# A change to a kernel

A Trainium2 kernel in raw Bass. Each change is traced through the code before it is run; then its result is given, and at the end why.

## The inputs

From the reference program:

~~~python
kernel_name = 'mk_sandwich_d2_jaxref_r4_eda5b8'
~~~

The reference program's inputs, by name, type and shape:

~~~text
L0_attn_x: float32 [8, 512, 256]
L0_attn_Wq: float32 [256, 1024]
L0_attn_Wk: float32 [256, 1024]
L0_attn_Wv: float32 [256, 1024]
L0_attn_Wo: float32 [1024, 256]
L0_attn_bo: float32 [256]
L0_ffn_weight: float32 [256, 256]
L0_ffn_disha: float32 [64, 256]
L1_attn_Wq: float32 [256, 256]
L1_attn_bq: float32 [256]
L1_attn_Wk: float32 [2, 256, 256]
L1_attn_bk: float32 [2, 256]
L1_attn_Wv: float32 [2, 256, 256]
L1_attn_bv: float32 [2, 256]
L1_attn_Wo: float32 [256, 256]
L1_attn_bo: float32 [256]
L1_attn_ln_g: float32 [256]
L1_attn_ln_b: float32 [256]
L1_ffn_wg: float32 [64, 256]
L1_ffn_shared_w1: float32 [1536, 256]
L1_ffn_shared_w2: float32 [256, 768]
L1_ffn_expert_w1: float32 [64, 1536, 256]
L1_ffn_expert_w2: float32 [64, 256, 768]
~~~

## The kernel

This version passes the check below. Parts that the changes do not touch are left out, as marked.

~~~python
from contextlib import ExitStack
import concourse.bass as bass
from concourse import mybir
from concourse.alu_op_type import AluOpType as ALU
ACT = mybir.ActivationFunctionType
AX = mybir.AxisListType.X
F32, BF16, U32 = mybir.dt.float32, mybir.dt.bfloat16, mybir.dt.uint32
P = 128
B, N, D = 8, 512, 256
T = N // P
C = D // P
H, DH = 16, 64
HP = H // 2
INNER = H * DH
L1H = 16
L1N = 1024
KS = 2
NE, TOPK, FFN, CAP = 64, 8, 768, 160
FC = FFN // P
# ... lines 20 to 26 stand in the diff
MASKED = 1e33
# ... lines 28 to 34 stand in the diff
def at(i, per, n):
    reg, k = i
    return k * per + n if reg is None else reg * per + (k * per + n)
def index(i):
    reg, k = i
    return k if reg is None else reg + k
def bass_sandwich(nc, x, wq, wk, wv, wo, bo, ffn_w, ffn_d, l1_wq, l1_wqT, l1_bq, l1_wk, l1_bk, l1_wv, l1_bv,
                  l1_wo, l1_bo, ln_g, ln_b, wgT, sw, ew, out):
    disp = nc.dram_tensor("disp", [SLOTS, ROW], F32).ap()
    acc = nc.dram_tensor("acc", [B * N + CAP, D], F32).ap()
    x3_d = nc.dram_tensor("x3_d", [B, P, T * D], F32).ap()
    hT_d = nc.dram_tensor("hT_d", [B, P, C * N], F32).ap()
    x_v = x.rearrange("b (t p) d -> b p t d", p=P)
    acc_v = acc[0:B * N].rearrange("(b t p) d -> b p t d", b=B, p=P)
    out_v = out.rearrange("b (t p) d -> b p t d", p=P)
    ctx = ExitStack()
    with ctx:
        def sb(name, shape, dt=F32):
            return ctx.enter_context(nc.sbuf_tensor(name, shape, dt))
        def sem(name):
            return ctx.enter_context(nc.semaphore(name))
        bank = [ctx.enter_context(nc.psum_tensor(f"bank{i}", [P, 512], F32)) for i in range(8)]
# ... lines 57 to 63 left out
        big_w = sb("big_w", [P, 2 * EWC])
        wq_s, wk_s, wv_s = (big_w[:, j * C * INNER:(j + 1) * C * INNER].rearrange("p (c f) -> p c f", c=C)
                            for j in range(3))
        wo_s = big_w[:, 3 * C * INNER:3 * C * INNER + HP * D].rearrange("p (h d) -> p h d", h=HP)
# ... lines 68 to 71 left out
        a_k = sb("a_k", [P, KS, C, D])
# ... lines 73 to 84 left out
        xs = sb("xs", [P, T, D])
        xa = sb("xa", [P, T, D])
# ... lines 87 to 89 left out
        v_s = sb("v_s", [P, T, INNER])
# ... lines 91 to 101 left out
        x1 = sb("x1", [P, T, D])
        x2 = sb("x2", [P, T, D])
        stats_a, stats_p = (sb(f"stats{i}", [P, T, 6]) for i in range(2))
        mv_a, mv_p = (sb(f"mv{i}", [P, T, 2]) for i in range(2))
        vare_a, vare_p = (sb(f"vare{i}", [P, T]) for i in range(2))
        rstd_a, rstd_p = (sb(f"rstd{i}", [P, T]) for i in range(2))
        newton_a, newton_p = (sb(f"newton{i}", [P, T]) for i in range(2))
        gram = sb("gram", [P, C, D + 4])
        ssum_b = sb("ssum_b", [P, C, P])
        t1 = sb("t1", [P, KS, C, D])
# ... lines 112 to 116 left out
        hT = sb("hT", [P, C, N])
# ... lines 118 to 132 left out
        slot = sb("slot", [P, T, TOPK], U32)
# ... lines 134 to 137 left out
        token_e, token_e2 = sb("token_e", [P, 2], U32), sb("token_e2", [CAPR, 2], U32)
        ew_s = big_w[:].rearrange("p (s f) -> p s f", s=2)
        pT_f = pT[:].rearrange("p a n -> p (a n)")
        sil = pT_f[:, 0:1024].rearrange("p (s n) -> p s n", s=2)
        act_e = pT_f[:, 1024:1024 + FC * CAP].rearrange("p (f n) -> p f n", f=FC)
        xbT = pT_f[:, 2048:2048 + C * CAP].rearrange("p (c n) -> p c n", c=C)
        eo = gram[:].rearrange("p c d -> p (c d)")[:, 0:C * CAP].rearrange("p (c n) -> p c n", c=C)
        xT_f, xTp_f = (x_[:].rearrange("p c n -> p (c n)") for x_ in (xT, xTp))
        xb = xT_f[:, 0:2 * ROW].rearrange("p (s d) -> p s d", s=2)
        xb2 = xTp_f[0:CAPR, 0:2 * ROW].rearrange("p (s d) -> p s d", s=2)
        ebo = qT[:, 1].rearrange("p (s d) -> p s d", s=2)
        ebo2 = qT[0:CAPR, 0].rearrange("p (s d) -> p s d", s=2)
        def chunks(x_):
# ... lines 151 to 160 stand in the diff
        ident_made, scales_made, setup_dve, setup_pe, ready = (
            sem("ident_made"), sem("scales_made"), sem("setup_dve"), sem("setup_pe"), sem("ready"))
        xs_loaded, xs_used, x1_loaded, x1_used = sem("xs_loaded"), sem("xs_used"), sem("x1_loaded"), sem("x1_used")
        att_order, x_normed, x_transposed, xT_ready = (
            sem("att_order"), sem("x_normed"), sem("x_transposed"), sem("xT_ready"))
        v_psum, v_ready = sem("v_psum"), sem("v_ready")
        q_psum, q_ready, k_psum, k_ready = sem("q_psum"), sem("q_ready"), sem("k_psum"), sem("k_ready")
        scores, biased, max_ready, exped = sem("scores"), sem("biased"), sem("max_ready"), sem("exped")
        rsum_ready, probs = sem("rsum_ready"), sem("probs")
        pT_psum, pT_ready, oT_psum, oT_ready = sem("pT_psum"), sem("pT_ready"), sem("oT_psum"), sem("oT_ready")
        wo_psum = sem("wo_psum")
        post_order, normed, transposed, xTp_ready, rows_psum = (
            sem("post_order"), sem("normed"), sem("transposed"), sem("xTp_ready"), sem("rows_psum"))
        gram_psum, gram_ready, ssum_ready = sem("gram_psum"), sem("gram_ready"), sem("ssum_ready")
        t1_psum, t1_ready, state_psum, sbd_ready = sem("t1_psum"), sem("t1_ready"), sem("state_psum"), sem("sbd_ready")
        mix_psum, mix_ready, bqs_ready = sem("mix_psum"), sem("mix_ready"), sem("bqs_ready")
        x3_ready, batch_stores, stored = sem("x3_ready"), sem("batch_stores"), sem("stored")
        logits_psum, lmax_ready, lexp_ready = sem("logits_psum"), sem("lmax_ready"), sem("lexp_ready")
        sel_ready, rank_psum, ranks_read, key8_ready, slot_ready = (
            sem("sel_ready"), sem("rank_psum"), sem("ranks_read"), sem("key8_ready"), sem("slot_ready"))
        dispatched, rows_sent = sem("dispatched"), sem("rows_sent")
        w1_loaded, w2_loaded = ([sem(f"{x_}{i}") for i in range(2)] for x_ in ("w1_loaded", "w2_loaded"))
        xb_loaded = [sem(f"xb_loaded{i}") for i in range(2)]
        xb_psum, xbT_ready, h_psum, sil_ready, act_ready = (
            sem("xb_psum"), sem("xbT_ready"), sem("h_psum"), sem("sil_ready"), sem("act_ready"))
        eo_psum, eo_ready, ebo_psum, tags_ready, ebo_ready, added, ebo_free = (
            sem("eo_psum"), sem("eo_ready"), sem("ebo_psum"), sem("tags_ready"), sem("ebo_ready"), sem("added"),
# ... lines 188 to 200 stand in the diff
        ROWS = 6
        POINTS = 2 * HP + 2
        PA, PB = 6, 7
        V_BANKS = 3, 4
        S_BANKS = 0, 1, 3
        T_BANKS = 4, 5, 2
        V_FIRST = 6
# ... lines 208 to 214 stand in the diff
        S_UNITS = [[(3, 0)], [(2, 0), (0, 3 * P)], [(1, 0)]]
        P_AT = {3: 0, 2: 512, 0: 896, 1: 1024}
        T_UNITS = [[(0, 0)], [(1, 0), (3, 384)], [(2, 0)]]
# ... lines 218 to 223 stand in the diff
        N_MADE = 18
        @block.sync
        def _(sp):
            col = "(c p) f -> p c f"
            sp.dma_start(xs[:], x_v[0]).then_inc(xs_loaded, 16)
            for dst, src in ((wv_s, wv), (wq_s, wq), (wk_s, wk)):
                sp.dma_start(dst, src.rearrange(col, p=P)).then_inc(att_loaded, 16)
            sp.dma_start(x1[:], x_v[0]).then_inc(x1_loaded, 16)
# ... lines 232 to 236 left out
            for k in range(KS):
                loads += [(a_k[:, k], l1_wk[k].rearrange(col, p=P)), (a_v[:, k], l1_wv[k].rearrange(col, p=P)),
                          (bv_b[:, k], l1_bv[k].partition_broadcast(P))]
            for dst, src in loads:
                sp.dma_start(dst, src).then_inc(post_loaded, 16)
            with nc.allow_non_contiguous_dma(reason="short bias columns"):
                for dst, src in ((bq_c, l1_bq), (lng_c, ln_g), (lnb_c, ln_b)):
                    sp.dma_start(dst[:], src.rearrange("(c p) -> p c", p=P)).then_inc(post_loaded, 16)
# ... lines 245 to 248 left out
            for rows, t in ((slots_v[0:P], 0), (slots_v[P:CAP], 1)):
                n = rows.shape[0]
                src = send[0:n, t:t + 1, :].to_broadcast([n, NE, ROW])
                sp.dma_start(rows, src).then_inc(zeros_made, 16)
            for b in range(EARLY, B):
                sp.dma_start(acc_v[b], y[:]).then_inc(zeros_made, 16)
            for rows in (acc[B * N:B * N + P], acc[B * N + P:]):
                sp.dma_start(rows, y[0:rows.shape[0], 0, :]).then_inc(zeros_made, 16)
            sp.sem_inc(stored, 1)
            def load_xs(a):
                sp.wait_ge(xs_used, at(a, 1, 0))
                sp.dma_start(xs[:], x_v[index(a)]).then_inc(xs_loaded, 16)
            def batch_out(p):
                sp.wait_ge(x3_ready, at(p, 1, 1))
                sp.dma_start(x3_d[index(p)], x2[:].rearrange("p t d -> p (t d)")).then_inc(batch_stores, 16)
                sp.wait_ge(xTp_ready, at(p, C * ROUNDS, C * ROUNDS))
                sp.dma_start(hT_d[index(p)], hT[:].rearrange("p c n -> p (c n)")).then_inc(batch_stores, 16)
                sp.wait_ge(batch_stores, at(p, 32, 32))
                sp.sem_inc(stored, 1)
            def iteration(a, p, following):
                sp.wait_ge(x1_used, at(p, 1, 1))
                sp.dma_start(x1[:], x_v[index(a)]).then_inc(x1_loaded, 16)
                if following is not None:
                    load_xs(following)
                batch_out(p)
            load_xs((None, 1))
            with sp.Fori(0, B - 2) as b:
# ... lines 276 to 282 stand in the diff
                sp.dma_start(ew_s[:, s, W1C:EWC], ew[e][:, W1C:EWC]).then_inc(w2_loaded[s], 16)
            sp.wait_ge(k_psum, HP * B)
            load_early(0)
            sp.wait_ge(x_transposed, C * B)
            load_early(1)
            sp.wait_ge(xs_used, B)
            load_early(2)
            sp.wait_ge(pT_psum, 3 * H * B)
            sp.dma_start(sw_s, sw).then_inc(sw_loaded, 16)
            sp.wait_ge(wo_psum, 2 * B)
            load_early(3)
# ... lines 294 to 303 stand in the diff
            disp_e = disp.rearrange("(e c) d -> e c d", c=CAP)
# ... lines 305 to 316 stand in the diff
                    load_rows(2 * j + (s + 2), s)
                    sp.wait_ge(h_psum, at((2 * j, s), 4, 4))
# ... lines 319 to 355 stand in the diff
            g.memset(ident[:], 0.0).then_inc(ident_made, 1)
            pool.wait_ge(ident_made, 1)
            g.affine_select(out=ident[:], in_=ident[:], compare_op=ALU.not_equal, fill=1.0, base=0,
                            pattern=[[-1, P]], channel_multiplier=1).then_inc(ident_made, 1)
# ... lines 360 to 376 left out
            g.iota(send[:, :, D + NE], pattern=[[P, T]], base=B * N, channel_multiplier=1,
# ... lines 378 to 390 left out
            pool.sem_inc(slot_ready, 1)
            def normalise(a, n):
                pool.wait_ge(exped, at(a, H * T, (n + 1) * T))
                pool.wait_ge(rsum_ready, at(a, H, n + 1))
                for t in range(T):
                    pr = prob[:, n % 4, P_AT[t]:P_AT[t] + COLS[t]]
                    i = g.tensor_tensor(pr, pr, rsum[:, n, t:t + 1].to_broadcast([P, COLS[t]]), ALU.mult)
# ... lines 398 to 402 left out
            def sent(r):
                pool.wait_ge(dispatched, at(r, 16 * T * TOPK, 16 * T * TOPK))
                pool.sem_inc(rows_sent, 1)
            def slots_wait(r):
                pool.wait_ge(slot_ready, at(r, 1, 1))
                pool.sem_inc(pool_passed, 1)
# ... lines 409 to 412 left out
            with pool.Fori(0, B - 1) as b:
# ... lines 414 to 419 left out
                    if n == SENDERS:
                        sent((b, 0))
            for r in range(B - 1, B + 1):
                slots_wait((None, r))
# ... lines 424 to 430 stand in the diff
                    e = (2 * j, s)
                    pool.wait_ge(ebo_ready, at(e, 2, 2))
                    pool.sem_inc(pool_passed, 1)
                    for src, idx in ((ebo[:, s], token_e), (ebo2[:, s], token_e2)):
                        g.indirect_dma_start(out=acc, out_offset=bass.IndirectOffsetOnAxis(ap=idx[:, s:s + 1], axis=0),
                                             in_=src, in_offset=None, bounds_check=B * N + CAP - 1,
# ... lines 437 to 442 stand in the diff
            def a_copy(dst, src):
                return a.activation(dst, src, ACT.Copy)
            def q_evac(i, hp):
                act.wait_ge(q_psum, at(i, HP, hp + 1))
                a.activation(qT[:, hp % 2], bank[2][:], ACT.Copy, scale=qscale[:, hp:hp + 1]).then_inc(q_ready, 1)
            def enter(i):
                for c in range(C):
                    act.wait_ge(x_transposed, at(i, C, c + 1))
                    a_copy(xT[:, c], bank[4 + c][:]).then_inc(xT_ready, 1)
                q_evac(i, 0)
                v_evac(i, range(V_FIRST))
            def v_evac(i, units):
                for u in units:
                    act.wait_ge(v_psum, at(i, 2 * T, u + 1))
                    a_copy(v_s[:, u // 2, (u % 2) * 512:(u % 2 + 1) * 512],
                           bank[V_BANKS[u % 2]][:]).then_inc(v_ready, 1)
            def exps(i, n):
# ... lines 460 to 462 left out
                for t in (3, 2, 0, 1):
                    at_t = slice(P_AT[t], P_AT[t] + COLS[t])
                    a.activation(prob[:, n % 4, at_t], prob[:, n % 4, at_t], ACT.Exp, bias=negmax[:, n, t:t + 1],
                                 scale=slope(n), accum_out=psumm[:, n, t:t + 1]).then_inc(exped, 1)
            def probs_out(i, n):
                for u in range(3):
                    m = 3 * n + u
                    act.wait_ge(pT_psum, at(i, 3 * H, m + 1))
                    a_copy(pT[:, n % 2, T_BASE[u]:T_BASE[u] + T_COLS[u]],
# ... lines 472 to 478 left out
            def o_evac(i, hp):
                act.wait_ge(oT_psum, at(i, HP, hp + 1))
                a_copy(oT[:, hp], bank[3][:]).then_inc(oT_ready, 1)
            def xT_evac(p, r, dst):
                for c in range(C):
                    act.wait_ge(transposed, at(p, C * ROUNDS, r * C + c + 1))
                    a_copy(dst[:, c], bank[PA + c][:]).then_inc(xTp_ready, 1)
            def post(p, point):
# ... lines 487 to 490 left out
                elif point == 4:
                    for c in range(C):
                        act.wait_ge(gram_psum, at(p, C, c + 1))
                        a_copy(gram[:, c, 0:D + 1], bank[PA + c][:, 0:D + 1]).then_inc(gram_ready, 1)
# ... lines 495 to 498 left out
                elif point == 8:
                    act.wait_ge(mix_psum, at(p, 1, 1))
                    a_copy(mix[:].rearrange("p c d -> p (c d)"), bank[PA][:]).then_inc(mix_ready, 1)
                elif point == 10:
                    xT_evac(p, R_L1O, xTp)
                elif point == 15:
                    act.wait_ge(stored, at(p, 1, 1))
                    xT_evac(p, R_MOE, hT)
# ... lines 507 to 525 left out
            with act.Fori(0, B - 1) as b:
# ... lines 527 to 536 left out
            def shared_silu(i, f):
                act.wait_ge(sh_psum, at(i, 2 * FC, 2 * f + 1))
                if f >= 2:
                    act.wait_ge(sact_ready, at(i, FC, f - 1))
                a.activation(sil[:, f % 2], bank[2 * (f % 2)][:], ACT.Silu).then_inc(ssil_ready, 1)
            for point in range(POINTS):
                if point:
                    post((None, B - 1), point)
                for i, f in UNITS[point]:
# ... lines 546 to 554 stand in the diff
            def silu(e, half):
                act.wait_ge(h_psum, at(e, 4, 2 * half + 1))
                a.activation(sil[:, half, 0:3 * CAP], bank[2 * half][:, 0:3 * CAP], ACT.Silu).then_inc(sil_ready, 1)
            def rows_back(e, s):
# ... lines 559 to 566 left out
            with act.Fori(0, NE // 2 - 1) as j:
                for s in range(2):
                    silu((2 * j, s + 1), 0)
                    rows_back((2 * j, s), s)
                    silu((2 * j, s + 1), 1)
            silu((None, NE - 1), 0)
# ... lines 573 to 607 stand in the diff
                rsqrt(did, in_order, vare, rstd, newton)
            def x_norm(i):
                count = [0]
                def did(ins):
                    count[0] += 1
                    return ins.then_inc(att_order, 1)
                def in_order():
                    dve.wait_ge(att_order, at(i, ATT_STEPS, count[0]))
# ... lines 616 to 618 left out
                moments(did, in_order, lambda t: xs[:, t, :], stats_a, mv_a, vare_a, rstd_a, newton_a)
                for t in range(T):
                    v.tensor_scalar(xa[:, t], xs[:, t, :], mv_a[:, t, 0:1], rstd_a[:, t:t + 1], ALU.subtract,
                                    ALU.mult).then_inc(x_normed, 1)
                dve.wait_ge(x_normed, at(i, T, T))
                dve.sem_inc(xs_used, 1)
                assert count[0] == ATT_STEPS, count[0]
# ... lines 626 to 629 left out
            def bias_and_max(i, n):
                if n >= 4:
                    dve.wait_ge(pT_psum, at(i, 3 * H, 3 * (n - 3)))
                for u, unit in enumerate(S_UNITS):
                    dve.wait_ge(scores, at(i, 3 * H, 3 * n + u + 1))
                    fixed()
                    for t, col in unit:
                        v.tensor_tensor_reduce(
                            out=prob[:, n % 4, P_AT[t]:P_AT[t] + COLS[t]],
                            in0=bank[S_BANKS[u]][:, col:col + COLS[t]], in1=dist[:, N - COLS[t]:N],
                            scale=1.0, scalar=LOWEST, op0=ALU.subtract, op1=ALU.max,
                            accum_out=rawmax[:, n, t:t + 1]).then_inc(biased, 1)
                dve.wait_ge(biased, at(i, H * T, (n + 1) * T))
                v.tensor_scalar(negmax[:, n], rawmax[:, n], -slope(n), None, ALU.mult).then_inc(max_ready, 1)
# ... lines 644 to 655 left out
            def post(p, point):
                def did(ins):
                    count[0] += 1
                    return ins.then_inc(post_order, 1)
                def in_order():
                    dve.wait_ge(post_order, at(p, POST_STEPS, count[0]))
                def norm(dst, src, signal=None):
                    moments(did, in_order, src, stats_p, mv_p, vare_p, rstd_p, newton_p)
                    scale(dst, src, signal)
                def scale(dst, src, signal=None):
                    for t in range(T):
                        ins = v.tensor_scalar(dst(t), src(t), mv_p[:, t, 0:1], rstd_p[:, t:t + 1], ALU.subtract,
                                              ALU.mult)
# ... lines 669 to 678 left out
                def rows(t):
                    return bank[PA + t // 2][:, (t % 2) * D:(t % 2 + 1) * D]
                def whole(x_):
                    return x_[:].rearrange("p t d -> p (t d)")
                def add_bias(j, bias):
                    return did(v.tensor_tensor(y[:, 2 * j:2 * j + 2],
                                               bank[PA + j][:].rearrange("p (t d) -> p t d", d=D),
                                               bias[:].rearrange("p (a d) -> p a d", a=1).to_broadcast([P, 2, D]),
                                               ALU.add))
                def per_tile(x_, n):
                    return x_[:].rearrange("p (t a) -> p t a", a=1).to_broadcast([P, T, n])
                if point == 0:
# ... lines 691 to 697 left out
                    did(v.tensor_tensor(whole(x1), whole(x1), whole(y), ALU.add))
                    in_order()
                    norm(xn_t, lambda t: x1[:, t, :], normed)
                elif point == 1:
                    dve.wait_ge(rows_psum, at(p, ROWS, 2))
                    norm(y_t, rows)
                elif point == 2:
                    dve.wait_ge(stored, at(p, 1, 1))
                    v.tensor_tensor(whole(x2), whole(x1), whole(y), ALU.add).then_inc(x1_used, 1)
# ... lines 707 to 712 left out
                elif point in (5, 6):
# ... lines 714 to 716 left out
                    for m in range(C):
                        v.scalar_tensor_tensor(out=t1[:, k, m], in0=bv_b[:, k], scalar=gram[:, m, D:D + 1],
                                               in1=bank[PA][:, m * D:(m + 1) * D], op0=ALU.mult,
                                               op1=ALU.add).then_inc(t1_ready, 1)
                    v.scalar_tensor_tensor(out=u_b[:, k], in0=bv_b[:, k], scalar=float(N), in1=bank[PB][:, 0:D],
                                           op0=ALU.mult, op1=ALU.add).then_inc(t1_ready, 1)
                elif point == 7:
# ... lines 724 to 735 left out
                    v.tensor_tensor(sbd[:], st[:, 0], st[:, 1], ALU.mult).then_inc(sbd_ready, 1)
# ... lines 737 to 753 left out
                elif point == 13:
                    v.tensor_tensor(whole(x2), whole(x2), whole(y), ALU.add).then_inc(x3_ready, 1)
# ... lines 756 to 761 left out
                elif point == 16:
# ... lines 763 to 766 left out
                    v.tensor_scalar(nlmax[:], nlmax[:], -1.0, None, ALU.mult).then_inc(lmax_ready, 1)
# ... lines 768 to 792 left out
                elif point == 17:
                    dve.wait_ge(rank_psum, at(p, 1, 1))
                    rank = bank[PB][:, T * NE:2 * T * NE].rearrange("p (t e) -> p t e", e=NE)
                    v.scalar_tensor_tensor(out=valid[:], in0=rank, scalar=float(CAP), in1=sel[:],
                                           op0=ALU.is_lt, op1=ALU.mult).then_inc(ranks_read, 1)
                    v.tensor_tensor(key[:], ebase[:].rearrange("p (a e) -> p a e", a=1).to_broadcast([P, T, NE]), rank,
                                    ALU.subtract).then_inc(ranks_read, 1)
                    did(v.tensor_reduce(cum_add[:], sel[:].rearrange("p t e -> p e t"), AX, ALU.add))
                    dve.wait_ge(ranks_read, at(p, 2, 2))
                    did(v.tensor_tensor(key[:], key[:], valid[:], ALU.mult))
                    in_order()
                    did(v.tensor_tensor(cum[:], cum[:], cum_add[:], ALU.add))
# ... lines 805 to 809 left out
                    v.tensor_scalar(slot[:], key8[:], -1.0, float(SLOTS), ALU.mult, ALU.add).then_inc(slot_ready, 1)
                    assert count[0] == POST_STEPS, count[0]
# ... lines 812 to 830 left out
            for c in range(C):
                setup(v.tensor_tensor(weff[:, c], weff[:, c], disha2[:], ALU.add))
                diag = slice(c * P, (c + 1) * P)
                setup(v.tensor_tensor(a_qT[:, c, diag], a_qT[:, c, diag], ident[:], ALU.add))
                setup(v.tensor_scalar(l1wo_s[:, c], l1wo_raw[:, c], lng_c[:, c:c + 1], None, ALU.mult))
                for k in range(KS):
                    setup(v.tensor_tensor(a_k[:, k, c, diag], a_k[:, k, c, diag], ident[:], ALU.add))
                    setup(v.tensor_tensor(a_v[:, k, c, diag], a_v[:, k, c, diag], ident[:], ALU.add))
            dve.wait_ge(setup_pe, 2 * C + 1)
            setup(v.tensor_tensor(l1bo_b[:], l1bo_b[:], bank[3][:, 0:D], ALU.add))
            dve.wait_ge(setup_dve, made[0])
            dve.wait_ge(zeros_made, 16 * N_ZEROS)
            dve.sem_inc(ready, 1)
# ... lines 844 to 858 left out
            with dve.Fori(0, B - 2) as b:
                iteration((b, 1), (b, 0), (b, 2))
            iteration((None, B - 1), (None, B - 2), None)
            def gate(i, f):
                dve.wait_ge(ssil_ready, at(i, FC, f + 1))
                dve.wait_ge(sh_psum, at(i, 2 * FC, 2 * f + 2))
                v.tensor_tensor(act_s[:, f], sil[:, f % 2], bank[2 * (f % 2) + 1][:], ALU.mult).then_inc(sact_ready, 1)
            for point in range(POINTS):
                post((None, B - 1), point)
                post((None, B - 1), point + 0.5)
                for i, f in UNITS[point]:
                    if f < FC:
                        gate((None, i), f)
# ... lines 872 to 874 left out
            def tags(e, s):
                dve.wait_ge(ebo_free, at(e, 1, 1))
                for dst, src in ((token_e, xb), (token_e2, xb2)):
                    v.tensor_copy(dst[:, s:s + 1], src[:, s, D + NE:ROW]).then_inc(tags_ready, 1)
                for dst, src in ((gate_e, xb), (gate_e2, xb2)):
                    v.tensor_copy(dst[:, s:s + 1], src[:, s, bass.ds(index((e[0], e[1] + D)), 1)]
                                  ).then_inc(tags_ready, 1)
            def expert(e, s, last=False):
                for half in range(2):
                    dve.wait_ge(sil_ready, at(e, 2, half + 1))
                    dve.wait_ge(h_psum, at(e, 4, 2 * half + 2))
                    v.tensor_tensor(act_e[:, 3 * half:3 * half + 3].rearrange("p f n -> p (f n)"),
                                    sil[:, half, 0:3 * CAP], bank[2 * half + 1][:, 0:3 * CAP],
                                    ALU.mult).then_inc(act_ready, 1)
# ... lines 889 to 895 left out
            rows_in((None, 0))
            tags((None, 0), 0)
            with dve.Fori(0, NE // 2 - 1) as j:
                for s in range(2):
# ... lines 900 to 951 stand in the diff
            def enter(i):
                pe.wait_ge(x_normed, at(i, T, T))
                for c in range(C):
                    for t in range(T):
                        ins = nc.tensor.transpose(bank[4 + c][:, t * P:(t + 1) * P], xa[:, t, c * P:(c + 1) * P],
# ... lines 957 to 988 left out
            def head_scores(i, n):
                hp, s = n // 2, n % 2
                for u, unit in enumerate(S_UNITS):
# ... lines 992 to 1010 left out
            def pair_transposes(i, hp):
                if hp == 0:
                    pe.wait_ge(v_ready, at(i, 2 * T, 2 * T))
                for s in range(2):
                    pe.wait_ge(probs, at(i, H, 2 * hp + s + 1))
                    for u, unit in enumerate(T_UNITS):
# ... lines 1017 to 1027 left out
            def pair_values(i, hp):
# ... lines 1029 to 1032 left out
                order = [(u, j) for u, unit in enumerate(T_UNITS) for j, _ in unit]
                for u, j in order:
                    pe.wait_ge(pT_ready, at(i, 3 * H, 6 * hp + 4 + u))
                    for s in range(2):
                        ins = mm(bank[3][s * DH:(s + 1) * DH, j * P:N],
                                 v_s[:, j, (2 * hp + s) * DH:(2 * hp + s + 1) * DH],
# ... lines 1039 to 1041 left out
            def rows_out(lhs, rhs, chunks, signal, tiles=range(T)):
                for t in tiles:
                    for c in range(chunks):
                        ins = mm(bank[PA + t // 2][:, (t % 2) * D:(t % 2 + 1) * D], lhs[:, c, t * P:(t + 1) * P],
                                 rhs(c), start=(c == 0), stop=(c == chunks - 1), skip_group_check=True)
                    if t % 2:
                        ins.then_inc(signal, 1)
            def leave(tiles):
                rows_out(oT, lambda c: wo_s[:, c], HP, wo_psum, tiles)
# ... lines 1051 to 1059 left out
            def post(p, point):
# ... lines 1061 to 1087 left out
                elif point == 7:
                    pe.wait_ge(t1_ready, at(p, 3 * KS, 3 * KS))
                    for k in range(KS):
                        for h in range(C):
                            for m in range(C):
                                ins = mm(bank[PA][:, (k * C + h) * P:(k * C + h + 1) * P],
                                         a_k[:, k, m, h * P:(h + 1) * P], t1[:, k, m, h * P:(h + 1) * P],
# ... lines 1095 to 1116 left out
                elif point == 16:
                    xT_wait(p, R_MOE)
                    for t in range(T):
                        for c in range(C):
                            ins = mm(bank[PB][:, t * NE:(t + 1) * NE], hT[:, c, t * P:(t + 1) * P], wg_s[:, c],
# ... lines 1122 to 1149 left out
            with pe.Fori(0, B - 1) as b:
# ... lines 1151 to 1169 left out
            sw2 = sw_s[:, W1C:EWC].rearrange("p (f d) -> p f d", f=FC)
            def shared_hidden(i, f, rows):
                if f >= 2:
                    pe.wait_ge(sact_ready, at(i, FC, f - 1))
                for part in (1, 0):
                    for c in range(C):
                        ins = mm(bank[2 * (f % 2) + 1 - part][:],
                                 sw1[:, c, (part * FC + f) * P:(part * FC + f + 1) * P], rows[:, c],
                                 start=(c == 0), stop=(c == C - 1))
                    ins.then_inc(sh_psum, 1)
            def shared_out(i, first_bank):
                pe.wait_ge(sact_ready, at(i, FC, FC))
                for t in range(T):
                    for f in range(FC):
                        ins = mm(bank[first_bank + t // 2][:, (t % 2) * D:(t % 2 + 1) * D],
                                 act_s[:, f, t * P:(t + 1) * P], sw2[:, f], start=(f == 0), stop=(f == FC - 1),
                                 skip_group_check=True)
                    if t % 2:
                        ins.then_inc(sout_psum, 1)
            pe.wait_ge(sw_loaded, 16)
            for point in range(POINTS):
                if point:
# ... lines 1192 to 1200 stand in the diff
                        shared_out((None, i), 4)
                if point == 0:
                    post((None, B - 1), point)
            def rows_in(e, s, j):
# ... lines 1205 to 1216 left out
            def expert(e, s, j, first=False, last=False):
                w1 = ew_s[:, s, 0:W1C].rearrange("p (c f) -> p c f", c=C)
                w2 = ew_s[:, s, W1C:EWC].rearrange("p (f d) -> p f d", f=FC)
                pe.wait_ge(w1_loaded[s], j * 16 + 16)
                pe.wait_ge(xbT_ready, at(e, 1, 1))
                for half in range(2):
                    for part in (1, 0):
                        for q in range(3):
                            f = part * FC + 3 * half + q
                            for c in range(C):
                                i = mm(bank[2 * half + 1 - part][:, q * CAP:(q + 1) * CAP], w1[:, c, f * P:(f + 1) * P],
# ... lines 1228 to 1234 left out
                for half in range(2):
                    pe.wait_ge(act_ready, at(e, 2, half + 1))
                    for c in range(C):
                        for f in range(3 * half, 3 * half + 3):
                            i = mm(bank[(4, 7)[c]][:, 0:CAP],
                                   w2[:, f, c * P:(c + 1) * P], act_e[:, f], start=(f == 0), stop=(f == FC - 1),
                                   skip_group_check=True)
                i.then_inc(eo_psum, 1)
            rows_in((None, 0), 0, 0)
            expert((None, 0), 0, 0, first=True)
            with pe.Fori(0, NE // 2 - 1) as j:
                expert((2 * j, 1), 1, j)
# ... lines 1247 to 1260 stand in the diff
    lead = w1.shape[:-2]
    a = np.swapaxes(w1, -1, -2).reshape(*lead, C, P, 2 * FFN)
    b = np.swapaxes(w2, -1, -2).reshape(*lead, FC, P, D)
    a = np.swapaxes(a, -3, -2).reshape(*lead, P, W1C)
    b = np.swapaxes(b, -3, -2).reshape(*lead, P, FC * D)
    return np.concatenate([a, b], axis=-1)
def kernel(**inputs):
# ... lines 1268 to 1282 left out
    out = nc.dram_tensor("out", [B, N, D], F32, kind="ExternalOutput").ap()
# ... lines 1284 to 1286 left out
~~~

## The check

Each version is built for the chip and then run in the instruction-level simulator with its race detector on. The run must end, and the outputs must be finite and agree with the reference within bounds. A version can fail by a data race, a semaphore race, a deadlock, NaN or inf, wrong values, a read of memory that it has not written, or a refusal by the build. The simulator fills memory that was never written with NaN and refuses most reads of bytes that still belong to an earlier tile. The race detector takes semaphore waits and drains, with what follows from them, as order. Queue order serves between TensorE's matmuls and transposes, except in the row-tile case below; on another engine it does not order a compute instruction's write after an earlier compute instruction's read, whatever the distance. It also counts as data races, when nothing orders them, two engines on one PSUM bank and 32-partition quadrant, reads included; two matmuls from different row tiles of one tiling mode into one bank and quadrant; and two Pool instructions in which different Q7 cores both read or both write the same 16 partitions, the cores being counted from each operand's start partition. A wait on an engine's compute instruction covers its earlier compute instructions. Most reads of SBUF or PSUM bytes last written under another tensor's name are refused, padding included.

## Change 1, to the kernel above

~~~diff
--- before.py
+++ after.py
@@ -20,7 +20,7 @@
 CAPR = CAP - P
 SLOTS = NE * CAP
 ROW = D + NE + 1
-EARLY = 4
+EARLY = 5
 LATE = B - EARLY
 EPS_LN = 1e-5
 EPS_F32 = 2.0 ** -23
@@ -28,7 +28,7 @@
 LOWEST = -3e38
 W1C = 2 * FFN * C
 EWC = W1C + FC * D
-ATT_STEPS, POST_STEPS, F_STEPS = 19, 179, (23, 25)
+ATT_STEPS, POST_STEPS = 19, 179
 RSQRT_GUESS = float(0x5F3759DF)
 def slope(h):
     return 1.0 / (2.0 ** (8.0 / H)) ** (h + 1)
@@ -151,10 +151,12 @@
             return x_[:].rearrange("p t d -> p (t d)").rearrange("p (c n) -> p c n", c=C)
         sw_s = prob[:].rearrange("p a n -> p (a n)")[:, 0:EWC]
         hT_early = [xT[:], chunks(xa), chunks(xs), oT[:, FC:HP]]
-        hT_late = [hT[:], chunks(xa)]
-        shared_rows = v_s[:].rearrange("p t f -> p (t f)").rearrange("p (b t d) -> p b t d", b=EARLY, d=D)
-        acc_f, x3_f = (shared_rows[:, 0], shared_rows[:, 1]), (x1[:], xs[:])
-        out_f = (x2[:], shared_rows[:, 2])
+        hT_late = [hT[:], chunks(xa), chunks(y)]
+        RB = len(hT_early)
+        shared_rows = v_s[:].rearrange("p t f -> p (t f)").rearrange("p (b t d) -> p b t d", b=RB, d=D)
+        acc_f = big_w[:, 0:B * T * D].rearrange("p (b t d) -> p b t d", b=B, d=D)
+        x3_f = [shared_rows[:, i] for i in range(RB)] + [
+            x1[:], xs[:], a_k[:].rearrange("p k c d -> p (k c) d"), x2[:]]
         act_s = oT[:, 0:FC]
         att_loaded, post_loaded, setup_made, zeros_made = (
             sem("att_loaded"), sem("post_loaded"), sem("setup_made"), sem("zeros_made"))
@@ -188,13 +190,13 @@
             sem("ebo_free"))
         sw_loaded = sem("sw_loaded")
         early_loaded, early_ready, early_stored = (
-            [sem(f"early_loaded{i}") for i in range(EARLY)], sem("early_ready"), sem("early_stored"))
-        late_loaded = [sem(f"late_loaded{i}") for i in range(2)]
+            [sem(f"early_loaded{i}") for i in range(RB)], sem("early_ready"),
+            [sem(f"early_stored{i}") for i in range(RB)])
+        late_loaded = [sem(f"late_loaded{i}") for i in range(LATE)]
         sh_psum, ssil_ready, sact_ready, sout_psum, sout_free = (
             sem("sh_psum"), sem("ssil_ready"), sem("sact_ready"), sem("sout_psum"), sem("sout_free"))
-        sums_loaded, f_order, f_made, out_stored, out_free = (
-            [sem(f"{x_}{i}") for i in ("_early", "_late")]
-            for x_ in ("sums_loaded", "f_order", "f_made", "out_stored", "out_free"))
+        sums_loaded = [sem(f"sums_loaded{i}") for i in range(B)]
+        f_order, f_scaled, f_made, out_stored = sem("f_order"), sem("f_scaled"), sem("f_made"), sem("out_stored")
         passed, pool_passed = sem("passed"), sem("pool_passed")
         ROUNDS = 4
         R_FFN, R_L1, R_L1O, R_MOE = range(ROUNDS)
@@ -208,7 +210,7 @@
         BEHIND = 3, 15
         X_NORM_AT = 6
         steps = [(i, f) for i in range(EARLY) for f in range(FC + 1)]
-        taken = [2, 2, 3, 1, 1, 1, 1, 1, 1, 2, 1, 2, 0, 1, 1, 0, 0]
+        taken = [4, 2, 3, 1, 1, 1, 1, 1, 1, 2, 1, 2, 0, 1, 1, 0, 1]
         taken.append(len(steps) - sum(taken))
         UNITS = [steps[sum(taken[:n]):sum(taken[:n + 1])] for n in range(POINTS)]
         COLS = [(t + 1) * P for t in range(T)]
@@ -218,6 +220,9 @@
         T_AT = {0: 0, 1: 512, 3: 896, 2: 1024}
         T_BASE = [0, 512, 1024]
         T_COLS = [512, 512, 256]
+        OUT_AFTER = 2
+        FINISH_ORDER = [0, EARLY, 1, 2, EARLY + 1, 3, 4]
+        HALVES = (0, 2), (2, 4)
         block = ctx.enter_context(nc.Block())
         N_POST = 12 + 4 * KS
         N_ZEROS = 2 + LATE + 2
@@ -276,7 +281,8 @@
                 iteration((b, 1), (b, 0), (b, 2))
             iteration((None, B - 1), (None, B - 2), None)
             def load_early(n):
-                sp.dma_start(hT_early[n], hT_d[n].rearrange("p (c n) -> p c n", c=C)).then_inc(early_loaded[n], 16)
+                sp.dma_start(hT_early[n % RB], hT_d[n].rearrange("p (c n) -> p c n", c=C)
+                             ).then_inc(early_loaded[n % RB], 16)
             def load_w1(e, s):
                 sp.dma_start(ew_s[:, s, 0:W1C], ew[e][:, 0:W1C]).then_inc(w1_loaded[s], 16)
             def load_w2(e, s):
@@ -294,10 +300,15 @@
             for e in range(2):
                 load_w1(e, e)
                 load_w2(e, e)
-            for i in range(EARLY):
+            sp.wait_ge(sh_psum, 2 * FC)
+            load_early(RB)
+            for i in range(RB):
                 sp.wait_ge(early_ready, 2 * i + 2)
-                sp.dma_start(acc_v[i], shared_rows[:, i]).then_inc(early_stored, 16)
-            batch_out((None, B - 1))
+                sp.dma_start(acc_v[i], shared_rows[:, i]).then_inc(early_stored[i], 16)
+                if i == OUT_AFTER:
+                    batch_out((None, B - 1))
+            sp.wait_ge(early_ready, 2 * EARLY)
+            sp.dma_start(acc_v[RB], shared_rows[:, 0]).then_inc(early_stored[0], 16)
             def load_rows(e, s):
                 sp.dma_start(xb[:, s], disp_e[e][0:P]).then_inc(xb_loaded[s], 16)
                 sp.dma_start(xb2[:, s], disp_e[e][P:CAP]).then_inc(xb_loaded[s], 16)
@@ -305,12 +316,9 @@
             sp.wait_ge(rows_sent, B + 1)
             for e in range(2):
                 load_rows(e, e)
-            def load_late(n, s):
-                r_, k = n
-                sp.dma_start(hT_late[s], hT_d[index((r_, k + EARLY))].rearrange("p (c n) -> p c n", c=C)
-                             ).then_inc(late_loaded[s], 16)
-            for s in range(2):
-                load_late((None, s), s)
+            for n in range(LATE):
+                sp.dma_start(hT_late[n], hT_d[n + EARLY].rearrange("p (c n) -> p c n", c=C)
+                             ).then_inc(late_loaded[n], 16)
             with sp.Fori(0, NE // 2 - 1) as j:
                 for s in range(2):
                     sp.wait_ge(tags_ready, at((2 * j, s), 4, 4))
@@ -319,37 +327,21 @@
                     load_w1(2 * j + (s + 2), s)
                     sp.wait_ge(eo_psum, at((2 * j, s), 1, 1))
                     load_w2(2 * j + (s + 2), s)
-            def load_sums(i, late):
-                r_, k = i
-                b = index((r_, k + late * EARLY))
-                sp.dma_start(acc_f[late], acc_v[b]).then_inc(sums_loaded[late], 16)
-                sp.dma_start(x3_f[late], x3_d[b].rearrange("p (t d) -> p t d", d=D)).then_inc(sums_loaded[late], 16)
-            def store_out(i, late):
-                r_, k = i
-                sp.wait_ge(f_made[late], at(i, 1, 1))
-                sp.dma_start(out_v[index((r_, k + late * EARLY))], out_f[late]).then_inc(out_stored[late], 16)
-            def next_sums(i, late):
-                store_out(i, late)
-                load_sums((i[0], i[1] + 1), late)
-                sp.wait_ge(out_stored[late], at(i, 16, 16))
-                sp.sem_inc(out_free[late], 1)
+            def store_out(b, tiles):
+                t0, t1 = tiles
+                sp.dma_start(out_v[b][:, t0:t1], acc_f[:, b, t0:t1]).then_inc(out_stored, 16)
             sp.wait_ge(ebo_free, NE + 2)
-            for late in range(2):
-                load_sums((None, 0), late)
-                sp.sem_inc(out_free[late], 1)
-            with sp.Fori(0, LATE // 2 - 1) as j:
-                for s in range(2):
-                    n = (2 * j, s)
-                    sp.wait_ge(sh_psum, at((2 * j, s + EARLY), 2 * FC, 2 * FC))
-                    load_late((2 * j, s + 2), s)
-                    for late in range(2):
-                        next_sums(n, late)
-            for late in range(2):
-                next_sums((None, LATE - 2), late)
-            for late in range(2):
-                store_out((None, LATE - 1), late)
-            for late in range(2):
-                sp.wait_ge(out_stored[late], 16 * LATE)
+            for b in FINISH_ORDER + [B - 1]:
+                sp.dma_start(acc_f[:, b], acc_v[b]).then_inc(sums_loaded[b], 16)
+                if b < B - 1:
+                    sp.dma_start(x3_f[b], x3_d[b].rearrange("p (t d) -> p t d", d=D)).then_inc(sums_loaded[b], 16)
+            for n, b in enumerate(FINISH_ORDER):
+                sp.wait_ge(f_made, n + 1)
+                store_out(b, (0, T))
+            for n, tiles in enumerate(HALVES):
+                sp.wait_ge(f_made, len(FINISH_ORDER) + n + 1)
+                store_out(B - 1, tiles)
+            sp.wait_ge(out_stored, 16 * (len(FINISH_ORDER) + len(HALVES)))
         @block.gpsimd
         def _(pool):
             g = nc.gpsimd
@@ -424,7 +416,8 @@
                 for j in range(T * TOPK):
                     send_rows(j // TOPK, j % TOPK)
                 sent((None, r))
-            pool.wait_ge(early_stored, 16 * EARLY)
+            for i in range(RB):
+                pool.wait_ge(early_stored[i], 32 if i == 0 else 16)
             pool.sem_inc(ebo_free, 2)
             with pool.Fori(0, NE // 2) as j:
                 for s in range(2):
@@ -437,6 +430,10 @@
                                              compute_op=ALU.add).then_inc(added, 16)
                     pool.wait_ge(added, at(e, 32, 32))
                     pool.sem_inc(ebo_free, 1)
+            for n, b in enumerate(FINISH_ORDER):
+                pool.wait_ge(f_scaled, (n + 1) * T)
+                pool.wait_ge(sums_loaded[b], 32)
+                g.tensor_tensor(acc_f[:, b], acc_f[:, b], x3_f[b], ALU.add).then_inc(f_made, 1)
         @block.scalar
         def _(act):
             a = nc.scalar
@@ -546,9 +543,11 @@
                     if f < FC:
                         shared_silu((None, i), f)
                     else:
+                        if i == RB:
+                            act.wait_ge(early_stored[0], 16)
                         for j in range(2):
                             act.wait_ge(sout_psum, 2 * i + j + 1)
-                            a_copy(shared_rows[:, i, 2 * j:2 * j + 2].rearrange("p t d -> p (t d)"),
+                            a_copy(shared_rows[:, i % RB, 2 * j:2 * j + 2].rearrange("p t d -> p (t d)"),
                                    bank[4 + j][:]).then_inc(early_ready, 1)
                 if point == 0:
                     post((None, B - 1), point)
@@ -573,35 +572,35 @@
             rows_back((None, NE - 2), 0)
             silu((None, NE - 1), 1)
             rows_back((None, NE - 1), 1)
-            with act.Fori(0, LATE) as n:
+            for n in range(LATE):
                 for f in range(FC):
-                    shared_silu((n, EARLY), f)
+                    shared_silu((None, n + EARLY), f)
         @block.vector
         def _(dve):
             v = nc.vector
             def fixed():
                 dve.sem_inc(passed, 1)
-            def means(did, in_order, src, stats, mv, vare):
-                for t in range(T):
+            def means(did, in_order, src, stats, mv, vare, tiles=(0, T)):
+                t0, t1 = tiles
+                for t in range(t0, t1):
                     did(v.bn_stats(stats[:, t, :], src(t)))
                 in_order()
                 fixed()
-                for t in range(T):
+                for t in range(t0, t1):
                     did(v.bn_aggr(mv[:, t, :], stats[:, t, :]))
                 in_order()
-                did(v.tensor_scalar(vare[:], mv[:, :, 1], EPS_LN, None, ALU.add))
+                did(v.tensor_scalar(vare[:, t0:t1], mv[:, t0:t1, 1], EPS_LN, None, ALU.add))
                 in_order()
-            def rsqrt(did, in_order, vare, rstd, newton):
-                did(v.tensor_scalar(rstd[:].bitcast(U32), vare[:].bitcast(U32), -0.5, RSQRT_GUESS, ALU.mult, ALU.add))
+            def rsqrt(did, in_order, vare, rstd, newton, tiles=(0, T)):
+                r_, n_, v_ = (x_[:, tiles[0]:tiles[1]] for x_ in (rstd, newton, vare))
+                did(v.tensor_scalar(r_.bitcast(U32), v_.bitcast(U32), -0.5, RSQRT_GUESS, ALU.mult, ALU.add))
                 for _ in range(3):
                     in_order()
-                    did(v.tensor_tensor(newton[:], rstd[:], rstd[:], ALU.mult))
-                    in_order()
-                    did(v.scalar_tensor_tensor(out=newton[:], in0=newton[:], scalar=-0.5, in1=vare[:], op0=ALU.mult,
-                                               op1=ALU.mult))
-                    in_order()
-                    did(v.scalar_tensor_tensor(out=rstd[:], in0=newton[:], scalar=1.5, in1=rstd[:], op0=ALU.add,
-                                               op1=ALU.mult))
+                    did(v.tensor_tensor(n_, r_, r_, ALU.mult))
+                    in_order()
+                    did(v.scalar_tensor_tensor(out=n_, in0=n_, scalar=-0.5, in1=v_, op0=ALU.mult, op1=ALU.mult))
+                    in_order()
+                    did(v.scalar_tensor_tensor(out=r_, in0=n_, scalar=1.5, in1=r_, op0=ALU.add, op1=ALU.mult))
                 in_order()
             def moments(did, in_order, src, stats, mv, vare, rstd, newton):
                 means(did, in_order, src, stats, mv, vare)
@@ -900,52 +899,54 @@
                     expert((2 * j, s), s)
             expert((None, NE - 2), 0)
             expert((None, NE - 1), 1, last=True)
-            f_count = [0, 0]
-            def finish(i, late, part, s=0):
-                def did(ins):
-                    f_count[late] += 1
-                    return ins.then_inc(f_order[late], 1)
-                def in_order():
-                    dve.wait_ge(f_order[late], at(i, F_STEPS[late], f_count[late]))
-                rows = acc_f[late]
-                def tile(t):
-                    return rows[:, t]
-                if part == 0:
-                    f_count[late] = 0
-                    dve.wait_ge(sums_loaded[late], at(i, 32, 32))
-                    if late:
-                        for j in range(2):
-                            dve.wait_ge(sout_psum, at((i[0], i[1] + EARLY), 2, j + 1))
-                            did(v.tensor_tensor(rows[:, 2 * j:2 * j + 2], rows[:, 2 * j:2 * j + 2],
-                                                bank[4 + 2 * s + j][:].rearrange("p (t d) -> p t d", d=D), ALU.add))
-                        in_order()
+            f_count = [0]
+            def f_did(ins):
+                f_count[0] += 1
+                return ins.then_inc(f_order, 1)
+            def f_in_order():
+                dve.wait_ge(f_order, f_count[0])
+            def sums(b, tiles=(0, T)):
+                rows, t0, t1 = acc_f[:, b], tiles[0], tiles[1]
+                dve.wait_ge(sums_loaded[b], 32 if b < B - 1 else 16)
+                if b >= EARLY:
+                    for j in range(t0 // 2, t1 // 2):
+                        dve.wait_ge(sout_psum, 2 * b + j + 1)
+                        f_did(v.tensor_tensor(rows[:, 2 * j:2 * j + 2], rows[:, 2 * j:2 * j + 2],
+                                              bank[4 + 2 * ((b - EARLY) % 2) + j][:].rearrange("p (t d) -> p t d", d=D),
+                                              ALU.add))
+                    f_in_order()
+                    if t1 == T:
                         dve.sem_inc(sout_free, 1)
-                    means(did, in_order, tile, stats_p, mv_p, vare_p)
-                else:
-                    rsqrt(did, in_order, vare_p, rstd_p, newton_p)
-                    for t in range(T):
-                        did(v.tensor_scalar(rows[:, t], rows[:, t], mv_p[:, t, 0:1], rstd_p[:, t:t + 1], ALU.subtract,
-                                            ALU.mult))
-                    in_order()
-                    dve.wait_ge(out_free[late], at(i, 1, 1))
-                    v.tensor_tensor(out_f[late], x3_f[late], rows, ALU.add).then_inc(f_made[late], 1)
-                    assert f_count[late] == F_STEPS[late], f_count
-            def gates_and_sums(n, s):
-                before = (n[0], n[1] - 1)
+                means(f_did, f_in_order, lambda t: rows[:, t], stats_p, mv_p, vare_p, tiles)
+            def scaled(b, tiles=(0, T)):
+                rows = acc_f[:, b]
+                rsqrt(f_did, f_in_order, vare_p, rstd_p, newton_p, tiles)
+                for t in range(*tiles):
+                    ins = v.tensor_scalar(rows[:, t], rows[:, t], mv_p[:, t, 0:1], rstd_p[:, t:t + 1], ALU.subtract,
+                                          ALU.mult)
+                    if b < B - 1:
+                        ins.then_inc(f_scaled, 1)
+                    else:
+                        f_did(ins)
+            def finish_last(tiles):
+                sums(B - 1, tiles)
+                scaled(B - 1, tiles)
+                f_in_order()
+                t = slice(*tiles)
+                v.tensor_tensor(acc_f[:, B - 1, t], acc_f[:, B - 1, t], x3_f[B - 1][:, t], ALU.add).then_inc(f_made, 1)
+            dve.sem_inc(sout_free, 2)
+            for n in range(LATE):
                 for f in range(FC):
-                    gate((n[0], n[1] + EARLY), f)
-                    if before != (None, -1) and f in (2, 3):
-                        finish(before, 1, f - 2, 1 - s)
-                for part in range(2):
-                    finish(n, 0, part)
-            dve.sem_inc(sout_free, 2)
-            gates_and_sums((None, 0), 0)
-            with dve.Fori(0, LATE // 2 - 1) as j:
-                gates_and_sums((2 * j, 1), 1)
-                gates_and_sums((2 * j, 2), 0)
-            gates_and_sums((None, LATE - 1), 1)
-            for part in range(2):
-                finish((None, LATE - 1), 1, part, 1)
+                    gate((None, n + EARLY), f)
+                    if n and f in (1, 3):
+                        sums(FINISH_ORDER[3 * n - 2 + f // 2])
+                    if n and f in (2, 4):
+                        scaled(FINISH_ORDER[3 * n - 2 + f // 2 - 1])
+                if n < LATE - 1 or len(FINISH_ORDER) > 3 * n:
+                    sums(FINISH_ORDER[3 * n])
+                    scaled(FINISH_ORDER[3 * n])
+            for tiles in HALVES:
+                finish_last(tiles)
         @block.tensor
         def _(pe):
             mm = nc.tensor.matmul
@@ -1192,9 +1193,9 @@
                     post((None, B - 1), point)
                 for i, f in UNITS[point]:
                     if f == 0:
-                        pe.wait_ge(early_loaded[i], 16)
+                        pe.wait_ge(early_loaded[i % RB], 16 + 16 * (i // RB))
                     if f < FC:
-                        shared_hidden((None, i), f, hT_early[i])
+                        shared_hidden((None, i), f, hT_early[i % RB])
                     else:
                         if i:
                             pe.wait_ge(early_ready, 2 * i)
@@ -1247,14 +1248,12 @@
                 expert((2 * j, 2), 0, j + 1)
             expert((None, NE - 1), 1, NE // 2 - 1, last=True)
             rows_back((None, NE - 1))
-            with pe.Fori(0, LATE // 2) as j:
-                for s in range(2):
-                    i = (2 * j, s + EARLY)
-                    pe.wait_ge(late_loaded[s], j * 16 + 16)
-                    for f in range(FC):
-                        shared_hidden(i, f, hT_late[s])
-                    pe.wait_ge(sout_free, at((2 * j, s), 1, 1))
-                    shared_out(i, 4 + 2 * s)
+            for n in range(LATE):
+                pe.wait_ge(late_loaded[n], 16)
+                for f in range(FC):
+                    shared_hidden((None, n + EARLY), f, hT_late[n])
+                pe.wait_ge(sout_free, n + 1)
+                shared_out((None, n + EARLY), 4 + 2 * (n % 2))
 _NAMES = ["x", "wq", "wk", "wv", "wo", "bo", "ffn_w", "ffn_d", "l1_wq", "l1_wqT", "l1_bq", "l1_wk", "l1_bk", "l1_wv",
           "l1_bv", "l1_wo", "l1_bo", "ln_g", "ln_b", "wgT", "sw", "ew"]
 def _gated_weights(np, w1, w2):
~~~

### Trace

1. The diff, hunk by hunk.
 - `EARLY` 4→5, so `LATE`=3. `F_STEPS` is dropped.
 - `hT_late` gains `chunks(y)`. `RB`=4. `acc_f` becomes eight row blocks in `big_w`. `x3_f` is v_s (four blocks), x1, xs, a_k, x2.
 - Semaphores: `early_stored` ×4, `late_loaded` ×3, `sums_loaded` ×8. `f_order`, `f_scaled`, `f_made` and `out_stored` are single.
 - `taken` is changed; `OUT_AFTER`, `FINISH_ORDER` and `HALVES` are added.
 - SP: `load_early` by `n % RB`, a fifth early unit, `batch_out` moved, late loads unrolled, and a new final load and store sequence.
 - Pool: waits on four `early_stored`, then seven residual adds.
 - Act: a wait at `i == RB`, and late silus unrolled.
 - DVE: tile ranges in `means`/`rsqrt`, and new `sums`, `scaled`, `finish_last`.
 - PE: `% RB` indices, and the late loop unrolled.

2. Units. There are 5·7=35 steps, `taken` sums to 23, and the last point gets 12. `POINTS`=18, and 17+1 entries match. Zeros: `N_ZEROS` = 2+3+2 = 7, which is the two slot DMAs, batches 5 to 7, and two dump blocks.

3. Does point 0 deadlock, now that f=2 and f=3 are there? PE waits `sact_ready` ≥1 and ≥2 before its `post` 0. DVE issues `post(0)` and `post(0.5)` before gate 0. Printed `post(0)` adds, norms and signals `normed`, which PE consumes later. Its first lines are left out, but `rows_psum` is first waited on at point 1, and the branch after `point == 0` is `point == 1`, so no 0.5 branch stands there. No cycle is visible. The writes of `act_s` into oT come after the DVE work on the wo rows, so that reuse raises nothing in the printed lines.

4. The fifth early unit. xT is reloaded after `sp.wait_ge(sh_psum, 2 * FC)` = 12, so unit 0 has finished reading xT. PE then waits `early_loaded[0]` ≥32, and its earlier wait for 16 was passed before 12 was reached. Act at i=4 waits `early_stored[0]` ≥16 before overwriting v_s block 0. SP issued store 0 before `batch_out`, so Act cannot be stuck behind it. Unit 2's copy is step 20, at point 13, and needs nothing from `batch_out(7)`. Act's point 15 needs `stored` ≥8: one initial increment plus seven from batches 0 to 6. The second store follows `early_ready` ≥10, and Pool waits for 32. This closes.

5. Reused storage. `acc_f` takes 8·4·256 = 8192 columns of big_w. EWC = 3072+1536 = 4608, and twice that is 9216, so it fits. Loads come after `ebo_free` ≥ NE+2 = 66. Pool gives 2 after all early stores, and one per expert after `added` is complete, so expert weights and shared rows are finished with. a_k holds 2·2·256 = 1024 elements, the size of T·D. y is loaded after `rows_sent` ≥9, which follows the last batch's `slot_ready` on DVE. x2 keeps batch 7's x3 from point 13, and no printed line writes it later. These close.

6. Late PE and DVE. PE writes banks 4/5, 6/7, 4/5 for b = 5, 6, 7, and DVE reads `4 + 2*((b - EARLY) % 2) + j`, the same banks. `sout_free` starts at 2. The third `shared_out` needs 3, which `sums(5)` gives at n=1, f=1, after waiting for its bank reads. `sout_psum` thresholds for b=5 are 11 and 12, following ten early increments. For b=7 they are 15 and 16. No deadlock.

7. DVE order by hand. n=0: 0. n=1: f=1,2 do 5, f=3,4 do 1, then the tail does 2. n=2: 6, 3, then tail 4. This is [0,5,1,2,6,3,4], equal to `FINISH_ORDER`. Each adds T to `f_scaled`, so Pool's thresholds 4, 8, …, 28 match.

8. Can the next batch overwrite mv_p while `scaled` still reads it, since `ins.then_inc(f_scaled, 1)` is not counted in `f_order`? The next `sums` issues `bn_stats` with `f_did` and then `f_in_order()`. That waits on an instruction later than the scales, and a wait covers earlier ones. `bn_aggr` comes after it. rstd_p and vare_p are written later still. Closed.

9. Pool's add uses three SBUF operands of fp32, which is legal; the Trainium skill forbids GpSimd PSUM, and none of the three lies there. It waits on `f_scaled` for the DVE writes and on `sums_loaded[b]` ≥32 for x3. In-place data is ordered.

10. Who increments `f_made`? Pool: `g.tensor_tensor(acc_f[:, b], acc_f[:, b], x3_f[b], ALU.add).then_inc(f_made, 1)`, seven times. DVE: `v.tensor_tensor(acc_f[:, B - 1, t], ...).then_inc(f_made, 1)`, twice. SP waits `f_made` ≥ 1…7 before storing `FINISH_ORDER[n]`, then ≥8 and ≥9 for the halves. Does anything hold DVE's first increment behind Pool's seventh? `finish_last` runs `sums(7)`: `sums_loaded[7]` ≥16 from SP, loaded before any store; `sout_psum` ≥15 from PE; then only `f_order`, which is DVE's own. No DVE wait names a Pool result. The Trainium skill's overview says that engines run in parallel and synchronise only through semaphores.

11. Values. After DVE's `scaled(4)`, Pool may have done six adds while the seventh runs or has not started. DVE's half 0 can add 1, so `f_made`=7 and SP stores batch 4 before its residual add. Likewise 8 can be six Pool increments plus two from DVE. Even if Pool's add is usually quicker than DVE's chain of small steps, the wait for 7 can be met by either engine's increment. No SP wait orders it: SP's earlier store waits do not reach DVE. The suspicion stands.

12. Other semaphores. `out_stored` is waited on only at its total, 16·9. `sums_loaded[b]` is waited on at its full total. `f_scaled` and `f_order` have one incrementing engine each. Only `f_made` mixes two.

13. Weighing. Units, banks, buffer reuse and the finish order close. The fault is `f_made`: Pool and DVE both raise it, unordered, under SP waits for intermediate values. It is structural, so the detector can see it on any schedule, and numbers may even come out right in the simulator's timing. An unordered store of batch 4 follows from the same fault; the semaphore report is the more direct one. Forecast: a semaphore race.

Verdict before the run: it fails with a semaphore race (chance of passing: 8 in 100).

### Result

The version failed with a semaphore race.

~~~text
SemaphoreRace: DVE (I-4913) increments semaphore 208:f_made from 7 to 8 and is not ordered after SP (I-261)'s wait for it >= 1, which can be met by Pool (I-931) (incremented it to 1) and also by this update: on hardware the wait may pass after either.
~~~

## Trying a fix

Steps 10, 11 and 13 found it: DVE I-4913 is `finish_last`'s add, raising 208:f_made from 7 to 8; I-931 is Pool's first residual add and I-261 SP's first wait. Counting DVE's two halves on their own semaphore separates them without making DVE wait for Pool.

~~~diff
--- before.py
+++ after.py
@@ -198,4 +198,5 @@
         sums_loaded = [sem(f"sums_loaded{i}") for i in range(B)]
         f_order, f_scaled, f_made, out_stored = sem("f_order"), sem("f_scaled"), sem("f_made"), sem("out_stored")
+        f_last = sem("f_last")
         passed, pool_passed = sem("passed"), sem("pool_passed")
         ROUNDS = 4
@@ -340,5 +341,5 @@
                 store_out(b, (0, T))
             for n, tiles in enumerate(HALVES):
-                sp.wait_ge(f_made, len(FINISH_ORDER) + n + 1)
+                sp.wait_ge(f_last, n + 1)
                 store_out(B - 1, tiles)
             sp.wait_ge(out_stored, 16 * (len(FINISH_ORDER) + len(HALVES)))
@@ -934,5 +935,5 @@
                 f_in_order()
                 t = slice(*tiles)
-                v.tensor_tensor(acc_f[:, B - 1, t], acc_f[:, B - 1, t], x3_f[B - 1][:, t], ALU.add).then_inc(f_made, 1)
+                v.tensor_tensor(acc_f[:, B - 1, t], acc_f[:, B - 1, t], x3_f[B - 1][:, t], ALU.add).then_inc(f_last, 1)
             dve.sem_inc(sout_free, 2)
             for n in range(LATE):
~~~

Pool alone now raises `f_made` to 7, and DVE alone raises `f_last` to 2, in the order of their stores. SP's waits for 1 to 7 and then 1 and 2 are all reachable, so no deadlock is added. The patch takes one more semaphore; number 208 leaves room below 256, though reserved ones are not printed. A race hidden behind the first report, in the reused buffers or left-out lines, is the main risk. Chance of passing: 87 in 100.

The patched version passed the check.

The pass confirms that, with `f_last` separate, the check finds no further fault and the extra semaphore fits; the patched version was not run on a chip. The patch cures the fault: seven Pool adds alone raise `f_made`, and two DVE adds alone raise `f_last`. DVE's last-batch adds may still overlap Pool's, so nothing of the change is given up. The printed lines show no other place to mend.

## Why change 1 failed

The message applies this rule: a wait that an increment it did not count can also meet is a semaphore race, unless that increment is ordered after the wait or after the increments that the wait counted. Before the change `f_made` was a pair, one semaphore for the early and one for the late batches, and DVE alone raised both.

A chip could give wrong values: engines are ordered only by semaphores, so if Pool fell behind, SP could store a batch of `FINISH_ORDER` before its x3 add. The waits for 8 and 9 still imply the half that they guard, since Pool gives only seven increments. Not run.

The trace in hindsight. The forecast was right. Step 10 decided it, by asking whether anything held DVE's first increment behind Pool's seventh; step 11 gave the wrong store that could follow. The message names the wait for 1 instead of 7, which is the same fault. Recounted: 35 units, 23 taken before the last point, 8192 of 9216 columns, seven Pool and two DVE increments. Two sentences are too wide, though the forecast does not rest on their excess: step 10's "No DVE wait names a Pool result", since `tags` waits on `ebo_free`, which Pool raises, and step 12's "Only `f_made` mixes two", since Pool and DVE both raise `slot_ready`. Steps 3 and 5 rest partly on left-out lines, step 3 for `post` at point 0 and step 5 for other users of y and x2; the patched version keeps those lines and passed, which settles those doubts for the check.

To carry over. When a change moves work to a second engine and both engines raise one semaphore, check each intermediate threshold: unless every increment that the wait does not count is ordered after the wait, or after the increments that it counts, the count may not say whose work is done.
